# Language tower: linear attention, GELU hidden layer, and quantized gated feed-forward

A Trainium2 kernel in raw Bass, and a series of changes to it. Each change is traced through the code, then its result is given.

Each engine runs its own instruction stream, and `steps` drives the pipelined stages as a few unrolled trips, a `Fori` over pairs of trips, and unrolled trips for the rest. In the gated stage the scalar engine scales block `t` of `x_all` into `x3s`, the vector engine clamps it into `xqb`, the tensor engine transposes it into `bank1[2 + u]`, and the scalar engine copies it to `xqT[u]`. The same trip carries block `t - 1` through `IC` chunks: gate and up matmuls, a Silu into a `silu` slot, and a vector product into `work`. The block maxima gathered in `pmax` then fix the scale of the down projection, whose result is added to `h_all` and stored by DMA. Counting semaphores, awaited through `after` or `wait_ge`, order the hand-overs between engines and the reuse of buffers and banks.

## The inputs

The reference program's inputs, by name, type and shape:

~~~text
x: int32 [16, 256]
L0_tok_symbol_table: float32 [250, 256]
L0_tok_level_emb: float32 [4, 256]
L0_tok_prec_emb: float32 [7, 256]
L0_tok_scale_weights: float32 [5]
L0_tok_freq_adjust: float32 [128]
L0_tok_comb_weights: float32 [5]
L0_attn_proj: float32 [16, 16, 64]
L0_attn_w_qkv: float32 [768, 256]
L0_attn_w_out: float32 [256, 256]
L0_attn_b_out: float32 [256]
L0_attn_gamma: float32 [256]
L0_attn_beta: float32 [256]
L0_attn_w1: float32 [1024, 256]
L0_attn_b1: float32 [1024]
L0_attn_w2: float32 [256, 1024]
L0_attn_b2: float32 [256]
L0_ffn_clip_x: float32 [1]
L0_ffn_clip_down: float32 [1]
L0_ffn_w_gate: float32 [704, 256]
L0_ffn_w_up: float32 [704, 256]
L0_ffn_w_down: float32 [256, 704]
~~~

## The kernel

This version passes the check below. Parts that the changes do not touch are left out, as marked.

~~~python
from contextlib import ExitStack
import concourse.bass as bass
from concourse import mybir
F32 = mybir.dt.float32
F16 = mybir.dt.float16
BF16 = mybir.dt.bfloat16
I32 = mybir.dt.int32
ALU = mybir.AluOpType
ACT = mybir.ActivationFunctionType
AX = mybir.AxisListType
ABSMAX = bass.bass_isa.ReduceOp.absmax
ds = bass.ds
P = 128
PI = 3.141592653589793
TWO_PI = (6.28125, 0.0019352436065673828, 6.357301884918343e-08)
ROUND = 12582912.0
QMAX = 127.0
TABLE_UP = 64.0
WEIGHT_UP = 32.0
KV_DOWN = 1.0 / 16.0
EPS_LN = 1e-5
EPS_ATTN = 1e-8
def language_tower(nc, x, table, lev_emb, prec_emb, scale_w, freq_adj, comb_w, proj, wqkvT, woT, b_out,
                   gamma, beta, w1T, b1, w2T, b2, clip_x, clip_down, w_gate, w_up, w_down,
                   freqs, columns, op_rows, identity, out):
    B, S = x.shape
    V, D = table.shape
    H, HD, F = proj.shape
    I = w_gate.shape[0]
    NT = S // P
    DC = D // P
    NS = freqs.shape[0]
    HALF = D // 2
    PAIRS = H // 2
    PD = 2 * HD
    HV = HD + 1
    HC = w1T.shape[1] // P
    IC = (I + P - 1) // P
    IF = I // P
    IR = I - IF * P
    BT = 2 * S
    NB = B * S // BT
    BK = BT // P
    PW = IF * BT + BT // 2
    LV = V - P
    NL = lev_emb.shape[0]
    K1 = 3 * PD + 1
    with ExitStack() as ctx:
        def sb(name, shape, dt):
            return ctx.enter_context(nc.sbuf_tensor(name, shape, dt))
        names = {}
        def sem(name):
            if name not in names:
                names[name] = ctx.enter_context(nc.semaphore(name))
            return names[name]
        def after(eng, name, count):
            if not (isinstance(count, int) and count <= 0):
                eng.wait_ge(sem(name), count)
        def live(s, n):
            return not isinstance(s, int) or 0 <= s < n
        def landed(s, parity, n):
            return 8 * n * s + (16 * n - 8 * n * parity)
        def steps(eng, total, head, pairs, body):
            for t in range(head):
                body(t, t % 2)
            with eng.Fori(0, pairs) as r:
                for u in range(2):
                    body(r * 2 + (head + u), (head + u) % 2)
            for t in range(head + 2 * pairs, total):
                body(t, t % 2)
        h_all = sb("h_all", [P, B * NT * D], F32)
        x_all = sb("x_all", [P, B * NT * D], F32)
        work = sb("work", [P, NB * PW], F32)
        room = {"work": 0, "h": 0, "x": 0, "hw": 0}
        def carve(where, shape, dt, parts=P):
            base = {"work": work, "h": h_all, "x": x_all, "hw": hid_w}[where]
            n = 1
            for v in shape:
                n *= v
            words = n if dt in (F32, I32) else (n + 1) // 2
            at = room[where]
            room[where] = at + words
# ... lines 83 to 94 left out
        ident = sb("ident", [P, P], F32)
        identb = sb("identb", [P, P], BF16)
        small = sb("small", [P, 64], F32)
        identh = sb("identh", [P, P], F16)
        pos_hl = sb("pos_hl", [P, 2, NT, D], F16)
        tab_hl = sb("tab_hl", [P, 2, 2, D], F16)
        wqkv_hl = sb("wqkv_hl", [P, 2, DC, 3 * D], F16)
        wo_hl = sb("wo_hl", [P, 2, DC, D], F16)
        hid_w = sb("hid_w", [P, DC * HC * P + HC * D], F32)
        pstack = sb("pstack", [K1, PAIRS, P], F16)
        bout_r = sb("bout_r", [P, D], F32)
        gamma_r = sb("gamma_r", [P, D], F32)
        beta_r = sb("beta_r", [P, D], F32)
        b2_r = sb("b2_r", [P, D], F32)
        b1_c = sb("b1_c", [P, HC], F32)
        wgT = sb("wgT", [P, DC, IC * P], BF16)
        wuT = sb("wuT", [P, DC, IC * P], BF16)
        wdT = sb("wdT", [P, IC, D], BF16)
        swg = sb("swg", [P, IC], F32)
        swu = sb("swu", [P, IC], F32)
        swd = sb("swd", [P, DC], F32)
        swd_r = sb("swd_r", [P, D], F32)
        gscale = sb("gscale", [P, 2, IC], F32)
        orow = sb("orow", [P, D], F32)
        amax = sb("amax", [P, B], F32)
        pmax = sb("pmax", [P, NB * 2], F32)
        qs = sb("qs", [P, 16], F32)
        mhalf = sb("mhalf", [P, NT], F32)
        psum = [ctx.enter_context(nc.psum_tensor(f"bank{i}", [P, 1024 if i < 4 else 512], F32)) for i in
                (0, 2, 4, 5, 6, 7)]
        bank2 = [psum[0], psum[1]]
        bank1 = psum[2:6]
        JOBS = (("x1T", 1, "x1T_lo", 1, 1), ("embed", 0, "h0", 1, 1), ("attn0", 3, "an", 2, 1), ("attn1", 3, "an", 2, 2),
                ("q", 1, "q_lo", 1, 1), ("k", 1, "k_lo", 1, 1), ("aT", 3, "aT_lo", 1, 1), ("v", 1, "v_lo", 1, 1),
                ("out", 3, "y", 1, 1), ("kv", 2, "kv_lo", 1, 1))
        JOB_NAMES = [job[0] for job in JOBS]
        def bank_of(u, job):
            return bank1[(len(JOBS) * u + JOB_NAMES.index(job)) % 4]
        w1_hl = carve("hw", [2, DC, HC * P], F16)
        w2_hl = carve("hw", [2, HC, D], F16)
        tok16 = sb("tok16", [B, S], I32)
        scan_a = carve("x", [S, 2], F32, B)
        scan_b = carve("x", [S, 2], F32, B)
        scan_o = carve("x", [S, 2], F32, B)
        lev_acc = carve("x", [6, S], F32, B)
        lev_i = sb("lev_i", [B, S], I32)
        fr = carve("x", [NS, HALF], F32)
        fadj = carve("x", [HALF], F32)
        arg = carve("x", [NT, NS * HALF], F32)
        turns = carve("x", [NT, NS * HALF], F32)
# ... lines 145 to 156 left out
        w2_raw = carve("h", [HC, D], F32)
        wg_raw = carve("h", [IC, D], F32)
        wu_raw = carve("h", [IC, D], F32)
        wd_raw = carve("work", [DC, I], F32)
        wq_b = carve("work", [IC, D], BF16)
        wu_b = carve("work", [IC, D], BF16)
        wd_b = carve("work", [DC, I], BF16)
        inv_w = sb("inv_w", [P, 16], F32)
        room["work"] = 0
        SW, CW, CLIP, MX, SUM, COEF = 0, 5, 10, 12, 14, 20
        KSYM, KLEV, KPRE, SIG, KB = 26, 27, 28, 30, 32
# ... lines 168 to 202 left out
        SILUS = silu.shape[1]
# ... lines 204 to 208 left out
        lev_dram = nc.dram_tensor("lev_dram", (B, S), I32).ap()
        qk_dram = nc.dram_tensor("qk_dram", (2, 2, 2, PAIRS, PD, S), F16).ap()
        out_v = out.rearrange("(n c) (t p) d -> n p (c t) d", p=P, c=BT // S)
        def rows(ap, n=NT):
            return ap.unsqueeze(1).to_broadcast([P, n, D])
        def gated_banks(i):
            full = [bank2[0][:, 0:512], bank2[0][:, 512:1024], bank2[1][:, 0:512], bank2[1][:, 512:1024],
                    bank1[0][:, :], bank1[1][:, :]]
            return full[2 * (i % 3)], full[2 * (i % 3) + 1]
        block = ctx.enter_context(nc.Block())
        @block.sync
        def _(sp):
            def load(dst, src, name):
                sp.dma_start(dst, src).then_inc(sem(name), 16)
            load(tok16[:, :], x, "tok16_in")
            load(cols[:, :], columns, "small_in")
# ... lines 225 to 246 left out
            def token_dma(s, u):
                if live(s, B):
                    after(sp, "onehot", 2 * s - 2)
                    row = ds(s, 1)
                    sp.dma_start(tokb[:, u, 0, :], x[row, :].to_broadcast([P, S])).then_inc(sem(f"tok_in{u}"), 16)
                    sp.dma_start(tokb[0:LV, u, 1, :], x[row, :].to_broadcast([LV, S])).then_inc(sem(f"tok_in{u}"), 16)
                    sp.dma_start(tokb[LV:P, u, 1, :], lev_dram[row, :].to_broadcast([P - LV, S])
                                 ).then_inc(sem(f"tok_in{u}"), 16)
# ... lines 255 to 271 left out
            def hidden_dma(t, u):
                if live(t, B):
                    after(sp, "x2T_mm", t - 1)
                    after(sp, "x2b", t - 1)
                    sp.dma_start(x2r[u], x_all[:, ds(t * (NT * D), NT * D)]).then_inc(sem(f"x2_in{u}"), 16)
            steps(sp, B + 2, 4, 6, hidden_dma)
            def store_dma(t, u):
                after(sp, "out_ready", t + 1)
                sp.dma_start(out_v[ds(t, 1)].squeeze(0), o_sb[u]).then_inc(sem(f"out_stored{u}"), 16)
            steps(sp, NB, 2, 3, store_dma)
            for u in range(2):
                sp.wait_ge(sem(f"out_stored{u}"), 8 * NB)
        @block.tensor
        def _(pe):
            def split_mm(dst, lhs, rhs, first, last, name=None):
                for n, (a, b) in enumerate(((0, 0), (0, 1), (1, 0))):
                    mm = pe.matmul(dst, lhs[a], rhs[b], start=first and n == 0, stop=last and n == 2)
                return mm
            pe.wait_ge(sem("tab_in"), 80)
            pe.matmul(bank1[0][:, 0:D], op_sb[0:7, :], prec_raw[0:7, :], start=True, stop=True
                      ).then_inc(sem("prec_mm"), 1)
            pe.wait_ge(sem("identb"), 1)
            for w, (src, name) in enumerate(((wq_b, "wg_quant"), (wu_b, "wu_quant"))):
                pe.wait_ge(sem(name), 1)
# ... lines 296 to 434 left out
            def hidden_pe(t, u):
                w = (u + 1) % 2
                s = t - 1
                if live(s, B):
                    after(pe, "x2T_lo", s + 1)
                    for q in range(HC // 2):
                        after(pe, "gelu", HC * s - HC + 2 * q + 2)
                        for m in range(2):
                            i = 2 * q + m
                            dst = bank2[q // 2][:, (i % 4) * S:(i % 4 + 1) * S]
                            for c in range(DC):
                                mm = split_mm(dst, [w1_hl[:, hl, c, i * P:(i + 1) * P] for hl in range(2)],
                                              [x2T[w][hl][:, c, :] for hl in range(2)], c == 0, c == DC - 1)
                        mm.then_inc(sem("up_mm"), 1)
                s = t
                if live(s, B):
                    after(pe, f"x2_in{u}", landed(s, u, 1))
                    after(pe, "x2T_lo", s - 1)
                    for c in range(DC):
                        for k in range(NT):
                            mm = pe.transpose(bank1[u][:, c * S + k * P:c * S + (k + 1) * P],
                                              x2r[u][:, k, c * P:(c + 1) * P], ident[:, :])
                    mm.then_inc(sem("x2T_mm"), 1)
                s = t - 2
                if live(s, B):
                    after(pe, "hid_lo", 2 * s + 2)
                    after(pe, "y2", s - 1)
                    for k in range(NT):
                        for c in range(HC):
                            mm = split_mm(bank1[2 + u][:, k * D:(k + 1) * D],
                                          [hid_hl[u][hl][:, c, k * P:(k + 1) * P] for hl in range(2)],
                                          [w2_hl[:, hl, c, :] for hl in range(2)], c == 0, c == HC - 1)
                    mm.then_inc(sem("down_mm"), 1)
            pe.wait_ge(sem("x2"), B)
            steps(pe, B + 2, 4, 6, hidden_pe)
            pe.wait_ge(sem("scale_ready"), 1)
            def gated_pe(t, u):
                s, w = t - 1, (u + 1) % 2
                for i in range(IC):
                    if i == IC // 2 and live(t, NB):
                        after(pe, "xq", t + 1)
                        after(pe, "xqT", t - 1)
                        dst = bank1[2 + u][:, :].bitcast(BF16)
                        for c in range(DC):
                            for k in range(BK):
                                mm = pe.transpose(dst[:, c * BT + k * P:c * BT + (k + 1) * P],
                                                  xqb[:, k * D + c * P:k * D + (c + 1) * P], identb[:, :])
                        mm.then_inc(sem("xqT_mm"), 1)
                    if live(s, NB):
                        if i == 0:
                            after(pe, "xqT", s + 1)
                        gate, up = gated_banks(i)
                        after(pe, "prod", IC * s + i - 2)
                        for dst, wT in ((gate, wgT), (up, wuT)):
                            for half in range(2 if i == IF else 1):
                                o = dst[0:P, 0:BT] if i < IF else dst[half * IR:(half + 1) * IR, 0:BT // 2]
                                for c in range(DC):
                                    at, n = (0, BT) if i < IF else (half * BT // 2, BT // 2)
                                    rhs = xqT[w][:, c * BT + at:c * BT + at + n]
                                    lhs = wT[:, c, i * P:(i + 1) * P] if i < IF else wT[:, c, i * P:i * P + IR]
                                    mm = pe.matmul(o, lhs, rhs, start=(c == 0), stop=(c == DC - 1))
                        mm.then_inc(sem("gated_mm"), 1)
            steps(pe, NB + 1, 2, 3, gated_pe)
            pe.wait_ge(sem("down_scale"), 1)
            def down_pe(t, u):
                s = t
                if live(s, NB):
                    after(pe, "pq", s + 1)
                    after(pe, "o_mul", 2 * s - 2)
                    for k in range(BK):
                        half = k // (BK // 2)
                        for i in range(IC):
                            if i < IF:
                                lhs, rhs = pq[u][:, i * BT + k * P:i * BT + (k + 1) * P], wdT[:, i, :]
                            else:
                                at = IF * BT + (k % (BK // 2)) * P
                                lhs = pq[u][half * IR:(half + 1) * IR, at:at + P]
                                rhs = wdT[half * IR:(half + 1) * IR, i, :]
                            mm = pe.matmul(bank2[u][:, k * D:(k + 1) * D], lhs, rhs, start=(i == 0), stop=(i == IC - 1))
                    mm.then_inc(sem("down2_mm"), 1)
            steps(pe, NB, 2, 3, down_pe)
        @block.scalar
        def _(act):
            A = nc.scalar.activation
            act.wait_ge(sem("softmax_in"), 1)
            A(small[:, SW:SW + 12], small[:, SW:SW + 12], ACT.Exp).then_inc(sem("softmax_exp"), 1)
            act.wait_ge(sem("wqkv_in"), 16)
            A(wqkv_hl[:, 0], w_qkv_raw, ACT.Copy, scale=WEIGHT_UP).then_inc(sem("wqkv_hi"), 1)
            act.wait_ge(sem("wo_in"), 16)
            A(wo_hl[:, 0], w_o_raw, ACT.Copy, scale=WEIGHT_UP).then_inc(sem("wo_hi"), 1)
            act.wait_ge(sem("sin_arg"), 1)
            scv = sc.rearrange("p t s (h e) -> p t (s h) e", e=2)
            A(scv[:, :, :, 0], arg, ACT.Sin).then_inc(sem("sines"), 1)
            act.wait_ge(sem("cos_arg"), 1)
            act.wait_ge(sem("sines"), 1)
            A(scv[:, :, :, 1], turns, ACT.Sin, scale=-1.0, bias=cols[:, 4:5]).then_inc(sem("sines"), 1)
            act.wait_ge(sem("tab64"), 1)
            A(tab_hl[:, 0], raw_tab, ACT.Copy).then_inc(sem("tab_hi"), 1)
            act.wait_ge(sem("pos_sum"), 1)
            A(pos_hl[:, 0], pos_tab, ACT.Copy).then_inc(sem("pos_hi"), 1)
            act.wait_ge(sem("w1_in"), 16)
            A(w1_hl[:, 0], w1_raw, ACT.Copy, scale=WEIGHT_UP).then_inc(sem("w1_hi"), 1)
            act.wait_ge(sem("w2_in"), 16)
            A(w2_hl[:, 0], w2_raw, ACT.Copy, scale=WEIGHT_UP).then_inc(sem("w2_hi"), 1)
            for w, dst in enumerate((wgT, wuT)):
                act.wait_ge(sem("wguT_mm"), w + 1)
                for c in range(DC):
                    ins = A(dst[:, c, :], bank2[w][:, 512 * c:512 * c + 384].bitcast(BF16), ACT.Copy)
            ins.then_inc(sem("act_setup"), 1)
            act.wait_ge(sem("setup_done"), 1)
            def attention_act(t, u):
                w = (u + 1) % 2
                def key_high(k):
                    after(act, "kfeat", 2 * s + k + 1)
                    after(act, "kv_mm", s)
                    A(kf[0][:, k, :], feat[k].rearrange("p a n -> p (a n)"), ACT.Copy).then_inc(sem("kf_hi"), 1)
                def query_exp(k):
                    after(act, "qfeat_mm", 2 * s + k + 1)
                    after(act, f"qf_lo{k}", s)
                    A(feat[2 + k].rearrange("p a n -> p (a n)"), bank2[k][:, :], ACT.Exp, bias=cols[:, 5:6]
                      ).then_inc(sem("qexp"), 1)
                def query_high(k):
                    after(act, "qfeat", 2 * s + k + 1)
                    after(act, "attn_mm", 2 * s)
                    A(qf[0][:, 4 * k:4 * k + 4, :], feat[2 + k], ACT.Copy).then_inc(sem("qf_hi"), 1)
                def qk_high(n, name):
                    after(act, name + "_mm", s + 1)
                    after(act, "qk_out", 16 * s)
                    A(qk_hl[:, 0, n], bank_of(u, name)[:, :].rearrange("p (c n) -> p c n", c=DC),
                      ACT.Copy, scale=1.0 / WEIGHT_UP).then_inc(sem(name + "_hi"), 1)
                s = t - 1
                if live(s, B):
# ... lines 567 to 598 left out
                if live(s, B):
                    after(act, "aT_mm", s + 1)
                    after(act, "out_mm", s)
                    A(aT[0], bank_of(u, "aT")[:, :].rearrange("p (c n) -> p c n", c=DC), ACT.Copy
                      ).then_inc(sem("aT_hi"), 1)
                s = t - 2
# ... lines 605 to 607 left out
                if live(s, B):
                    after(act, "nmr2", s + 1)
                    for k in range(NT):
                        A(y[:, k, :], y[:, k, :], ACT.Identity, scale=rstd[:, 1, k:k + 1], bias=nmr[:, 1, k:k + 1]
                          ).then_inc(sem("yn"), 1)
                s = t - 2
# ... lines 614 to 616 left out
                if live(s, B):
                    after(act, "v_mm", s + 1)
                    after(act, "kv_mm", s - 1)
                    A(v_hl[w][0][:, :, :, 0:HD].rearrange("p k h d -> p (k h) d"),
                      bank_of(u, "v")[:, :].rearrange("p (h d) -> p h d", d=HD),
                      ACT.Copy, scale=1.0 / WEIGHT_UP).then_inc(sem("v_hi"), 1)
                s = t
                if live(s, B):
# ... lines 625 to 628 left out
                    for k in range(NT):
                        A(x1r[u][:, k, :], h_all[:, ds(t * (NT * D) + k * D, D)], ACT.Identity,
                          scale=rstd[:, 0, k:k + 1], bias=nmr[:, 0, k:k + 1]).then_inc(sem("x1"), 1)
                s = t - 2
                if live(s, B):
                    query_high(1)
                s = t - 2
                if live(s, B):
                    after(act, "kv_mm", s + 1)
                    kvb = bank_of(u, "kv")[:, 0:PAIRS * 2 * HV].rearrange("p (g d) -> p g d", g=PAIRS)
                    for e in range(2):
                        A(kv_hl[0][e * F:(e + 1) * F, :, e * HV:(e + 1) * HV],
                          kvb[e * F:(e + 1) * F, :, e * HV:(e + 1) * HV],
                          ACT.Copy, scale=KV_DOWN).then_inc(sem("kv_hi"), 1)
            steps(act, B + 4, 5, 5, attention_act)
            act.wait_ge(sem("x2"), B)
            def hidden_act(t, u):
                w = (u + 1) % 2
                s = t - 1
                if live(s, B):
                    for c in range(HC):
                        k, g = c // 4, c % 4
                        after(act, "up_mm", HC // 2 * s + c // 2 + 1)
                        if g == 0:
                            after(act, "hid_lo", 2 * s - 1 + k)
                        A(hid[k][:, g, :], bank2[k][:, g * S:(g + 1) * S], ACT.Gelu, scale=1.0 / WEIGHT_UP,
                          bias=b1_c[:, c:c + 1]).then_inc(sem("gelu"), 1)
                        if g == 3:
                            after(act, "gelu", HC * s + c + 1)
                            after(act, "down_mm", s - 1)
                            A(hid_hl[w][0][:, 4 * k:4 * k + 4, :], hid[k], ACT.Copy).then_inc(sem("hid_hi"), 1)
                s = t
                if live(s, B):
                    after(act, "x2T_mm", s + 1)
                    after(act, "up_mm", HC // 2 * s - HC // 2)
                    A(x2T[u][0], bank1[u][:, :].rearrange("p (c n) -> p c n", c=DC), ACT.Copy
                      ).then_inc(sem("x2T_hi"), 1)
            steps(act, B + 2, 4, 6, hidden_act)
            act.wait_ge(sem("scale_ready"), 1)
            def gated_act(t, u):
                s = t - 1
                if live(t, NB):
                    after(act, "xq_sub", t)
                    A(x3s, x_all[:, ds(t * (BK * D), BK * D)], ACT.Identity,
                      scale=qs[:, 4:5], bias=cols[:, 6:7]).then_inc(sem("x3s"), 1)
                for i in range(IC):
                    if i == IC // 2 and live(t, NB):
                        after(act, "xqT_mm", t + 1)
                        after(act, "gated_mm", IC * t - IC)
                        A(xqT[u], bank1[2 + u][:, :].bitcast(BF16), ACT.Copy).then_inc(sem("xqT"), 1)
                    if live(s, NB):
                        n = BT if i < IF else BT // 2
                        after(act, "gated_mm", IC * s + i + 1)
                        after(act, "prod", IC * s + i + 1 - SILUS)
                        A(silu[:, i % SILUS, 0:n], gated_banks(i)[0][:, 0:n], ACT.Silu, scale=gscale[:, 0, i:i + 1]
                          ).then_inc(sem("silu"), 1)
            steps(act, NB + 1, 2, 3, gated_act)
            act.wait_ge(sem("down_scale"), 1)
            def down_act(t, u):
                s = t
                if live(s, NB):
                    after(act, "pq_sub", s - 1)
                    A(pr[u], work[:, ds(t * PW, PW)], ACT.Identity, scale=qs[:, 5:6], bias=cols[:, 6:7]
                      ).then_inc(sem("pr"), 1)
            steps(act, NB, 2, 3, down_act)
        @block.vector
        def _(dve):
            chain = [0]
            def link(ins):
                chain[0] += 1
                ins.then_inc(sem("dve_chain"), 1)
                dve.wait_ge(sem("dve_chain"), chain[0])
            def named(ins, name):
                marks[name] = marks.get(name, 0) + 1
                ins.then_inc(sem(name), 1)
                dve.wait_ge(sem(name), marks[name])
            marks = {}
            TS, TT, STT = dve.tensor_scalar, dve.tensor_tensor, dve.scalar_tensor_tensor
            sm = small[:, :]
            link(dve.memset(scan_a, 0.0))
# ... lines 709 to 721 left out
            wv = small[:, SW:SW + 10].rearrange("p (a b) -> p a b", a=2)
            link(dve.tensor_reduce(small[:, MX:MX + 2], wv, AX.X, ALU.max))
            link(TS(small[:, CLIP:CLIP + 2], small[:, CLIP:CLIP + 2], -1.0, None, ALU.mult))
            named(TT(wv, wv, small[:, MX:MX + 2].unsqueeze(2).to_broadcast([P, 2, 5]), ALU.subtract), "softmax_in")
# ... lines 726 to 731 left out
            for part in TWO_PI:
                link(STT(out=arg, in0=turns, scalar=-part, in1=arg, op0=ALU.mult, op1=ALU.add))
            named(TS(arg, arg, PI, -PI, ALU.min, ALU.max), "sin_arg")
            named(STT(out=turns, in0=arg, scalar=-1.0, in1=arg, op0=ALU.mult, op1=ALU.max), "cos_arg")
            dve.wait_ge(sem("softmax_exp"), 1)
            link(dve.tensor_reduce(small[:, SUM:SUM + 2], wv, AX.X, ALU.add))
            link(dve.reciprocal(small[:, SUM:SUM + 2], small[:, SUM:SUM + 2]))
            link(TT(wv, wv, small[:, SUM:SUM + 2].unsqueeze(2).to_broadcast([P, 2, 5]), ALU.mult))
# ... lines 740 to 780 left out
            for w, (raw, q, s, name) in enumerate(((wg_raw, wq_b, swg, "wg"), (wu_raw, wu_b, swu, "wu"),
                                                   (wd_raw, wd_b, swd, "wd"))):
                n = raw.shape[1]
                dve.wait_ge(sem(name + "_in"), 16 * (3 if w < 2 else 1))
                link(dve.tensor_reduce(s[:, :], raw, AX.X, ALU.max, apply_absolute_value=True))
                link(TS(s[:, :], s[:, :], 1.0 / QMAX, None, ALU.mult))
# ... lines 787 to 814 left out
            def compare(s, u):
                if live(s, B):
                    after(dve, f"tok_in{u}", landed(s, u, 3))
                    after(dve, "embed_mm", s)
                    for c in range(2):
                        TS(onehot[:, c, :], tokb[:, u, c, :], cols[:, 2 + c:3 + c], None, ALU.is_equal
                           ).then_inc(sem("onehot"), 1)
            def features(k, slot, exp_name, name, s):
                after(dve, exp_name, 2 * s + k + 1)
                f = feat[slot + k].rearrange("p a n -> p (a n)")
                STT(out=f, in0=f, scalar=1.0, in1=bank2[k][:, :], op0=ALU.min, op1=ALU.max).then_inc(sem(name), 1)
            def attention_dve(t, u):
                w = (u + 1) % 2
# ... lines 828 to 955 left out
            def split_low(s, u, n, name):
                STT(out=qk_hl[:, 1, n], in0=bank_of(u, name)[:, :].rearrange("p (c n) -> p c n", c=DC),
                    scalar=1.0 / WEIGHT_UP, in1=qk_hl[:, 0, n], op0=ALU.mult, op1=ALU.subtract
                    ).then_inc(sem(name + "_lo"), 1)
# ... lines 960 to 962 left out
            def hidden_dve(t, u):
# ... lines 964 to 978 left out
                if live(s, B):
# ... lines 980 to 982 left out
                    base = b2_slot(t, u)
                    STT(out=y2.rearrange("p k d -> p (k d)"), in0=bank1[2 + u][:, :], scalar=1.0 / WEIGHT_UP,
                        in1=base, op0=ALU.mult, op1=ALU.add).then_inc(sem("y2"), 1)
                    after(dve, "y2", s + 1)
# ... lines 987 to 1004 left out
                if live(s, B):
                    hs = h1[w]
                    after(dve, "h1_beta", s + 1)
                    TT(h_all[:, ds(s * (NT * D), NT * D)], h_all[:, ds(s * (NT * D), NT * D)],
                       hs.rearrange("p k d -> p (k d)"), ALU.add).then_inc(sem("h1"), 1)
                    dve.wait_ge(sem("setup_done"), 1)
                    after(dve, "h1", s + 1)
                    for k in range(NT):
                        ins = dve.bn_stats(stats[:, 1, k, :], h_all[:, ds(s * (NT * D) + k * D, D)])
                    ins.then_inc(sem("bn4"), 1)
                    dve.wait_ge(sem("setup_done"), 1)
# ... lines 1016 to 1018 left out
                    ins.then_inc(sem("ag4"), 1)
                    after(dve, "ag4", s + 1)
                    TS(veps[:, 1, :], mv[:, 1, :, 1], EPS_LN, None, ALU.add).then_inc(sem("veps4"), 1)
                    after(dve, "rstd4", s + 1)
                    STT(out=nmr[:, 1, :], in0=mv[:, 1, :, 0], scalar=-1.0, in1=rstd[:, 1, :], op0=ALU.mult, op1=ALU.mult
                        ).then_inc(sem("nmr4"), 1)
                    after(dve, "nmr4", s + 1)
                    for k in range(NT):
                        TS(x_all[:, ds(s * (NT * D) + k * D, D)], h_all[:, ds(s * (NT * D) + k * D, D)],
                           rstd[:, 1, k:k + 1], nmr[:, 1, k:k + 1], ALU.mult, ALU.add).then_inc(sem("x3"), 1)
                    after(dve, "x3", NT * s + NT)
                    dve.tensor_reduce(amax[:, ds(s, 1)], x_all[:, ds(s * (NT * D), NT * D)], AX.X, ALU.max,
                                      apply_absolute_value=True).then_inc(sem("amax"), 1)
            def b2_slot(t, u):
                return x2b[u].rearrange("p k d -> p (k d)")
            steps(dve, B + 3, 4, 6, hidden_dve)
            dve.wait_ge(sem("amax"), B)
            link_reduce = dve.tensor_reduce(qs[:, 0:1], amax[:, :], AX.X, ALU.max)
            named(link_reduce, "amax_all")
            dve.wait_ge(sem("gmax"), 1)
            link(TT(qs[:, 2:3], qs[:, 1:2], small[:, SIG:SIG + 1], ALU.mult))
            link(dve.reciprocal(qs[:, 4:5], qs[:, 2:3]))
            link(TS(gscale[:, 0, :], swg[:, :], qs[:, 2:3], None, ALU.mult))
            named(TS(gscale[:, 1, :], swu[:, :], qs[:, 2:3], None, ALU.mult), "scale_ready")
            def gated_dve(t, u):
                s = t - 1
                for i in range(IC):
                    if i == 1 and live(t, NB):
                        after(dve, "x3s", t + 1)
                        after(dve, "xqT_mm", t)
                        TS(xqb, x3s, -ROUND, QMAX, ALU.add, ALU.min).then_inc(sem("xq_sub"), 1)
                    if i == 2 and live(t, NB):
                        after(dve, "xq_sub", t + 1)
                        TS(xqb, xqb, -QMAX - 1.0, None, ALU.max).then_inc(sem("xq"), 1)
                    if live(s, NB):
                        n = BT if i < IF else BT // 2
                        after(dve, "silu", IC * s + i + 1)
                        STT(out=work[:, ds(s * PW + i * BT, n)], in0=gated_banks(i)[1][:, 0:n],
                            scalar=gscale[:, 1, i:i + 1], in1=silu[:, i % SILUS, 0:n], op0=ALU.mult, op1=ALU.mult
                            ).then_inc(sem("prod"), 1)
                if live(s, NB):
                    after(dve, "prod", IC * s + IC)
                    dve.tensor_reduce(pmax[:, ds(s, 1)], work[:, ds(s * PW, PW)], AX.X, ALU.max,
                                      apply_absolute_value=True).then_inc(sem("pmax"), 1)
            steps(dve, NB + 1, 2, 3, gated_dve)
            dve.wait_ge(sem("pmax"), NB)
            named(dve.tensor_reduce(qs[:, 6:7], pmax[:, 0:NB], AX.X, ALU.max), "pmax_all")
            dve.wait_ge(sem("gpmax"), 1)
            link(TT(qs[:, 8:9], qs[:, 7:8], small[:, SIG + 1:SIG + 2], ALU.mult))
            link(TS(orow[:, :], swd_r[:, :], qs[:, 8:9], None, ALU.mult))
            named(dve.reciprocal(qs[:, 5:6], qs[:, 8:9]), "down_scale")
            def down_dve(t, u):
                s = t
                if live(s, NB):
                    after(dve, "pr", s + 1)
                    after(dve, "down2_mm", s - 1)
                    TS(pq[u], pr[u], -ROUND, QMAX, ALU.add, ALU.min).then_inc(sem("pq_sub"), 1)
                    after(dve, "pq_sub", s + 1)
                    TS(pq[u], pq[u], -QMAX - 1.0, None, ALU.max).then_inc(sem("pq"), 1)
                s, w = t - 1, (u + 1) % 2
                if live(s, NB):
                    after(dve, "down2_mm", s + 1)
                    after(dve, f"out_stored{w}", landed(s - 2, w, 1))
                    for half in range(2):
                        TT(o_sb[w][:, 2 * half:2 * half + 2, :], bank2[w][:, 512 * half:512 * half + 512].rearrange(
                            "p (k d) -> p k d", k=2), rows(orow[:, :]), ALU.mult).then_inc(sem("o_mul"), 1)
            steps(dve, NB + 1, 3, 2, down_dve)
        @block.gpsimd
        def _(pool):
            def load(dst, src, name):
                pool.dma_start(dst, src).then_inc(sem(name), 16)
            pool.memset(raw_tab, 0.0).then_inc(sem("tab_zero"), 1)
            pool.memset(p_raw, 0.0).then_inc(sem("proj_zero"), 1)
            load(w_o_raw, woT.rearrange("(c p) n -> p c n", p=P), "wo_in")
            for name, dst, src in (("wg_in", wg_raw, w_gate), ("wu_in", wu_raw, w_up)):
                load(dst[:, 0:IF, :], src[0:IF * P, :].rearrange("(c p) n -> p c n", p=P), name)
                for half in range(2):
                    load(dst[half * IR:(half + 1) * IR, IF, :], src[IF * P:I, :], name)
            load(wd_raw, w_down.rearrange("(c p) n -> p c n", p=P), "wd_in")
            load(w1_raw, w1T.rearrange("(c p) n -> p c n", p=P), "w1_in")
            load(w2_raw, w2T.rearrange("(c p) n -> p c n", p=P), "w2_in")
            for dst, src in ((bout_r, b_out), (gamma_r, gamma), (beta_r, beta), (b2_r, b2)):
                load(dst[:, :], src.unsqueeze(0).to_broadcast([P, D]), "bias_in")
            load(b1_c[:, :], b1, "bias_in")
            pool.memset(ones_mat, 1.0).then_inc(sem("ones_ready"), 1)
            pool.wait_ge(sem("bias_in"), 80)
            pool.wait_ge(sem("setup_done"), 1)
            def power(n, s):
                after(pool, f"veps{n}", s + 1)
                pool.tensor_tensor(rstd[:, (n - 1) % 2, :], veps[:, (n - 1) % 2, :], mhalf[:, :], ALU.pow
                                   ).then_inc(sem(f"rstd{n}"), 1)
# ... lines 1110 to 1165 left out
            pool.wait_ge(sem("amax_all"), 1)
            pool.partition_all_reduce(qs[:, 1:2], qs[:, 0:1], P, ABSMAX).then_inc(sem("gmax"), 1)
            pool.wait_ge(sem("pmax_all"), 1)
            pool.partition_all_reduce(qs[:, 7:8], qs[:, 6:7], P, ABSMAX).then_inc(sem("gpmax"), 1)
            def down_pool(t, u):
                s = t
                if live(s, NB):
                    after(pool, "o_mul", 2 * s + 2)
                    ov = o_sb[u].rearrange("p k d -> p (k d)")
                    pool.tensor_tensor(ov, ov, h_all[:, ds(t * (BK * D), BK * D)], ALU.add).then_inc(sem("out_ready"), 1)
            steps(pool, NB, 2, 3, down_pool)
def kernel(x, L0_tok_symbol_table, L0_tok_level_emb, L0_tok_prec_emb, L0_tok_scale_weights, L0_tok_freq_adjust,
# ... lines 1178 to 1183 left out
    def a(v, turned=False):
        v = np.asarray(v)
        return np.ascontiguousarray(v.T if turned else v)
    D, V = L0_tok_symbol_table.shape[1], L0_tok_symbol_table.shape[0]
# ... lines 1188 to 1213 left out
    aps = [nc.dram_tensor(f"in_{k}", v.shape, mybir.dt.from_np(v.dtype), kind="ExternalInput").ap() for k, v in ins.items()]
    out = nc.dram_tensor("out_h", (x.shape[0], x.shape[1], D), F32, kind="ExternalOutput").ap()
# ... lines 1216 to 1219 left out
~~~

## The check

Each version is built for the chip and then run in the instruction-level simulator with its race detector on. The run must end, and the outputs must be finite and agree with the reference within bounds. A version can fail by a data race (a PSUM bank conflict among them), a semaphore race, a deadlock, NaN or inf, wrong values, a read of memory that it has not written, or a refusal by the build. The simulator fills memory that was never written with NaN and refuses most reads of bytes that still belong to an earlier tile.

## Change 1, to the kernel above

~~~diff
--- before.py
+++ after.py
@@ -666,22 +666,24 @@
             steps(act, B + 2, 4, 6, hidden_act)
             act.wait_ge(sem("scale_ready"), 1)
             def gated_act(t, u):
-                s = t - 1
-                if live(t, NB):
-                    after(act, "xq_sub", t)
+                s = t
+                if live(s, NB):
+                    after(act, "xq_sub", s)
                     A(x3s, x_all[:, ds(t * (BK * D), BK * D)], ACT.Identity,
                       scale=qs[:, 4:5], bias=cols[:, 6:7]).then_inc(sem("x3s"), 1)
-                for i in range(IC):
-                    if i == IC // 2 and live(t, NB):
-                        after(act, "xqT_mm", t + 1)
-                        after(act, "gated_mm", IC * t - IC)
-                        A(xqT[u], bank1[2 + u][:, :].bitcast(BF16), ACT.Copy).then_inc(sem("xqT"), 1)
-                    if live(s, NB):
+                    after(act, "xqT_mm", s + 1)
+                    after(act, "gated_mm", IC * s - IC)
+                    A(xqT[u], bank1[2 + u][:, :].bitcast(BF16), ACT.Copy
+                      ).then_inc(sem("xqT"), 1)
+                s = t - 1
+                if live(s, NB):
+                    for i in range(IC):
                         n = BT if i < IF else BT // 2
+                        j = i % 3
+                        src = [bank2[0][:, 0:512], bank2[1][:, 0:512], bank1[0][:, :]][j][:, 0:n]
                         after(act, "gated_mm", IC * s + i + 1)
-                        after(act, "prod", IC * s + i + 1 - SILUS)
-                        A(silu[:, i % SILUS, 0:n], gated_banks(i)[0][:, 0:n], ACT.Silu, scale=gscale[:, 0, i:i + 1]
-                          ).then_inc(sem("silu"), 1)
+                        after(act, "prod", IC * s + i - 1)
+                        A(silu[:, i % 2, 0:n], src, ACT.Silu, scale=gscale[:, 0, i:i + 1]).then_inc(sem("silu"), 1)
             steps(act, NB + 1, 2, 3, gated_act)
             act.wait_ge(sem("down_scale"), 1)
             def down_act(t, u):
~~~

The change makes `gated_act` copy `xqT` for block `t` before its whole Silu loop for block `t - 1`, alternates two `silu` slots by `i % 2`, and lists the gate banks inline. Two things are to be checked: whether the waits of `gated_act`, `gated_pe` and `gated_dve` can all be met in their new order, and whether each `silu` slot written is the one `gated_dve` reads.

In the new `gated_act`, `after(act, "xqT_mm", s + 1)` with `s = t` stands in front of every Silu of block `t - 1`. `IC` is 6, since setup copies 384 words, 768 BF16 values, into the `IC * P` columns of `wgT`. Trip 0 goes through and leaves `x3s`, `xq_sub`, `xq`, `xqT_mm` and `xqT` at 1. At trip 1 ACT raises `x3s` to 2 and waits for `xqT_mm` >= 2. PE issues chunks 0 to 2 of block 0, whose `prod` counts are not positive, and at `i == IC // 2` waits for `xq` >= 2. DVE begins trip 1 at `i` = 0 with a wait for `silu` >= 1, ahead of its `i == 1` and `i == 2` branches. The first `silu` increment lies behind ACT's wait. ACT needs PE, PE needs DVE, and DVE needs ACT.

ACT writes `silu[:, i % 2, 0:n]` and DVE reads `silu[:, i % SILUS, 0:n]`. These agree for six chunks only where `SILUS` is 2. The circle closes before any Silu issues, so no Silu writes a slot.

Verdict: it deadlocks.

Result: the version deadlocked.

~~~text
DeadlockException: Deadlock detected!
simulate(): machine quiescent with 50 timeline(s) still parked — deadlock:
  core 0 I-272: parked on SemWait { wait: SyncWait { sync_type: semaphore, id: 123, ant_name: Some("out_ready"), wait_mode: sem_ge_imm, wait_value: Some(1), wait_reg: None }, receive_overhead_ns: 0 }
  core 0 I-2841: parked on DeviceAcquire { device: Engine { engine: PE, component: WAIT_STAGE }, role: OTHER, parts: DeviceParts { mask: 65535, mode: 0 } }
  core 0 I-2841: parked on SemWait { wait: SyncWait { sync_type: semaphore, id: 171, ant_name: Some("xq"), wait_mode: sem_ge_imm, wait_value: Some(2), wait_reg: None }, receive_overhead_ns: 29 }
  core 0 I-2842: parked on DeviceAcquire { device: Engine { engine: PE, component: WAIT_STAGE }, role: OTHER, parts: DeviceParts { mask: 65535, mode: 0 } }
[cut]
~~~

## Change 2, to the kernel above

This one passes the check and is taken as given; a later change starts from it.

~~~diff
--- before.py
+++ after.py
@@ -117,7 +117,7 @@
         gscale = sb("gscale", [P, 2, IC], F32)
         orow = sb("orow", [P, D], F32)
         amax = sb("amax", [P, B], F32)
-        pmax = sb("pmax", [P, NB * 2], F32)
+        pmax = sb("pmax", [P, NB * IC], F32)
         qs = sb("qs", [P, 16], F32)
         mhalf = sb("mhalf", [P, NT], F32)
         psum = [ctx.enter_context(nc.psum_tensor(f"bank{i}", [P, 1024 if i < 4 else 512], F32)) for i in
@@ -1040,6 +1040,10 @@
             link(dve.reciprocal(qs[:, 4:5], qs[:, 2:3]))
             link(TS(gscale[:, 0, :], swg[:, :], qs[:, 2:3], None, ALU.mult))
             named(TS(gscale[:, 1, :], swu[:, :], qs[:, 2:3], None, ALU.mult), "scale_ready")
+            def largest(s, i):
+                after(dve, "prod", IC * s + i + 1)
+                dve.tensor_reduce(pmax[:, ds(s * IC + i, 1)], work[:, ds(s * PW + i * BT, BT if i < IF else BT // 2)],
+                                  AX.X, ALU.max, apply_absolute_value=True).then_inc(sem("pmax"), 1)
             def gated_dve(t, u):
                 s = t - 1
                 for i in range(IC):
~~~

## Change 3, on top of change 2

~~~diff
--- before.py
+++ after.py
@@ -1060,13 +1060,13 @@
                         STT(out=work[:, ds(s * PW + i * BT, n)], in0=gated_banks(i)[1][:, 0:n],
                             scalar=gscale[:, 1, i:i + 1], in1=silu[:, i % SILUS, 0:n], op0=ALU.mult, op1=ALU.mult
                             ).then_inc(sem("prod"), 1)
+                    if live(s, NB) and i > 0:
+                        largest(s, i - 1)
                 if live(s, NB):
-                    after(dve, "prod", IC * s + IC)
-                    dve.tensor_reduce(pmax[:, ds(s, 1)], work[:, ds(s * PW, PW)], AX.X, ALU.max,
-                                      apply_absolute_value=True).then_inc(sem("pmax"), 1)
+                    largest(s, IC - 1)
             steps(dve, NB + 1, 2, 3, gated_dve)
-            dve.wait_ge(sem("pmax"), NB)
-            named(dve.tensor_reduce(qs[:, 6:7], pmax[:, 0:NB], AX.X, ALU.max), "pmax_all")
+            dve.wait_ge(sem("pmax"), NB * IC)
+            named(dve.tensor_reduce(qs[:, 6:7], pmax[:, :], AX.X, ALU.max), "pmax_all")
             dve.wait_ge(sem("gpmax"), 1)
             link(TT(qs[:, 8:9], qs[:, 7:8], small[:, SIG + 1:SIG + 2], ALU.mult))
             link(TS(orow[:, :], swd_r[:, :], qs[:, 8:9], None, ALU.mult))
~~~

The change replaces the one reduction of `work` per block with a call of `largest` per chunk, one chunk behind its product except for the last, and reduces all of `pmax` at the end. Two things are to be checked: whether the slices that `largest` reads cover every product in `work` once written, and whether all `NB * IC` columns of `pmax` are written before the `pmax_all` reduction.

`largest(s, i)` reads `work` from `s * PW + i * BT`, over `BT` words for `i < IF` and `BT // 2` for the last chunk. Those are the offset and length of the STT that writes product `i`, and they add up to `PW = IF * BT + BT // 2`. The loop calls `largest(s, i - 1)` for `i > 0` and `largest(s, IC - 1)` follows it, so each chunk is read once. Each call first waits for `prod` >= `IC * s + i + 1`. Only that STT raises `prod`, and the Trainium skill's PSUM page calls the VectorE queue strict FIFO, so the count covers product `i`. The awaited STT is already issued, and the STT issued after it writes the next slice.

Column `s * IC + i` of `pmax` receives the maximum. `steps` visits `t` = 0, 1, then 2 to 7, then 8 up to `NB`, so `s` is live from 0 to `NB - 1` and the columns run from 0 to `NB * IC - 1`, the full width. Each write adds 1 to `pmax`. The wait for `NB * IC` therefore needs every column, and the maximum of chunk maxima is the block maximum.

Verdict: it passes the check.

Result: the version passed the check.

## Change 4, to the kernel above

~~~diff
--- before.py
+++ after.py
@@ -469,20 +469,20 @@
             steps(pe, B + 2, 4, 6, hidden_pe)
             pe.wait_ge(sem("scale_ready"), 1)
             def gated_pe(t, u):
+                s = t
+                if live(s, NB):
+                    after(pe, "xq", s + 1)
+                    after(pe, "xqT", s - 1)
+                    dst = bank1[2 + u][:, :].bitcast(BF16)
+                    for c in range(DC):
+                        for k in range(BK):
+                            mm = pe.transpose(dst[:, c * BT + k * P:c * BT + (k + 1) * P],
+                                              xqb[:, k * D + c * P:k * D + (c + 1) * P], identb[:, :])
+                    mm.then_inc(sem("xqT_mm"), 1)
                 s, w = t - 1, (u + 1) % 2
-                for i in range(IC):
-                    if i == IC // 2 and live(t, NB):
-                        after(pe, "xq", t + 1)
-                        after(pe, "xqT", t - 1)
-                        dst = bank1[2 + u][:, :].bitcast(BF16)
-                        for c in range(DC):
-                            for k in range(BK):
-                                mm = pe.transpose(dst[:, c * BT + k * P:c * BT + (k + 1) * P],
-                                                  xqb[:, k * D + c * P:k * D + (c + 1) * P], identb[:, :])
-                        mm.then_inc(sem("xqT_mm"), 1)
-                    if live(s, NB):
-                        if i == 0:
-                            after(pe, "xqT", s + 1)
+                if live(s, NB):
+                    after(pe, "xqT", s + 1)
+                    for i in range(IC):
                         gate, up = gated_banks(i)
                         after(pe, "prod", IC * s + i - 2)
                         for dst, wT in ((gate, wgT), (up, wuT)):
~~~

The change moves the transposes of `xqb` for block `t` in `gated_pe` from the middle of the matmul loop for block `t - 1` to before it. Two things are to be checked: whether `xq` can reach `s + 1` without any `gated_mm` increment that `gated_pe` issues after that wait, and whether `bank1[2 + u]` has no pending reader when the transposes write it.

At trip 0 DVE has no live product, so its `i == 1` and `i == 2` branches raise `xq_sub` and `xq` to 1. PE transposes block 0, and ACT copies it, leaving `xqT_mm` and `xqT` at 1. At trip 1 PE now begins with `after(pe, "xq", s + 1)`, a wait for `xq` >= 2, while `gated_mm` is still 0. DVE raises `xq` to 2 only in its `i == 2` branch, and at `i` = 0 of that trip it waits for `silu` >= 1. ACT raises `x3s` to 2 and then waits for `gated_mm` >= 1 before the first Silu. The matmuls that raise `gated_mm` stand behind PE's own wait. PE needs DVE, DVE needs ACT, and ACT needs PE, so no count moves again.

`bank1[2 + u]` is read in this stage by ACT's copy into `xqT[u]`. `after(pe, "xqT", s - 1)` covers blocks 0 to `s - 2`, and block `s - 2` is the previous user of the same bank. The hidden stage's `y2` reads precede `scale_ready` on DVE, which PE awaits. This place holds; the circle at trip 1 stops the program.

Verdict: it deadlocks.

Result: the version deadlocked.

~~~text
DeadlockException: Deadlock detected!
simulate(): machine quiescent with 50 timeline(s) still parked — deadlock:
  core 0 I-272: parked on SemWait { wait: SyncWait { sync_type: semaphore, id: 123, ant_name: Some("out_ready"), wait_mode: sem_ge_imm, wait_value: Some(1), wait_reg: None }, receive_overhead_ns: 0 }
  core 0 I-2828: parked on DeviceAcquire { device: Engine { engine: PE, component: WAIT_STAGE }, role: OTHER, parts: DeviceParts { mask: 65535, mode: 0 } }
  core 0 I-2828: parked on SemWait { wait: SyncWait { sync_type: semaphore, id: 171, ant_name: Some("xq"), wait_mode: sem_ge_imm, wait_value: Some(2), wait_reg: None }, receive_overhead_ns: 29 }
  core 0 I-2829: parked on DeviceAcquire { device: Engine { engine: PE, component: WAIT_STAGE }, role: OTHER, parts: DeviceParts { mask: 65535, mode: 0 } }
[cut]
~~~
